# A change to a kernel

A Trainium2 kernel in raw Bass. Each change is traced through the code before it is run; then its result is given, and at the end why.

## The inputs

From the reference program:

~~~python
kernel_name = 'mk_decoder_postln_d1_seqx_r4_9ef18f'
~~~

The reference program's inputs, by name, type and shape:

~~~text
x: float32 [16, 128, 256]
ctx_1024: float32 [16, 128, 256]
L0_attn_wq_lin: float32 [256, 256]
L0_attn_bq_lin: float32 [256]
L0_attn_wk_lin: float32 [256, 256]
L0_attn_bk_lin: float32 [256]
L0_attn_wv_lin: float32 [256, 256]
L0_attn_bv_lin: float32 [256]
L0_attn_wq_loc: float32 [256, 256]
L0_attn_bq_loc: float32 [256]
L0_attn_wk_loc: float32 [256, 256]
L0_attn_bk_loc: float32 [256]
L0_attn_wv_loc: float32 [256, 256]
L0_attn_bv_loc: float32 [256]
L0_attn_wo: float32 [256, 256]
L0_attn_bo: float32 [256]
L0_attn_wg1: float32 [768, 256]
L0_attn_bg1: float32 [256]
L0_attn_wg2: float32 [256, 256]
L0_attn_bg2: float32 [256]
L0_attn_rel_bias: float32 [129, 16]
L0_attn_ln_g: float32 [256]
L0_attn_ln_b: float32 [256]
L0_xattn_Wq: float32 [256, 256]
L0_xattn_Wk: float32 [256, 256]
L0_xattn_Wv: float32 [256, 256]
L0_xattn_Wo: float32 [256, 256]
L0_ffn_router_weight: float32 [32, 256]
L0_ffn_router_bias: float32 [32]
L0_ffn_gate_w: float32 [32, 128, 256]
L0_ffn_up_w: float32 [32, 128, 256]
L0_ffn_down_w: float32 [32, 256, 128]
L0_ffn_shared_gate_w: float32 [256, 256]
L0_ffn_shared_up_w: float32 [256, 256]
L0_ffn_shared_down_w: float32 [256, 256]
~~~

## The kernel

This version passes the check below. Parts that the changes do not touch are left out, as marked.

~~~python
from contextlib import ExitStack
import concourse.bass as bass
import numpy as np
from concourse import mybir
F32 = mybir.dt.float32
F16 = mybir.dt.float16
BF16 = mybir.dt.bfloat16
ALU = mybir.AluOpType
ACT = mybir.ActivationFunctionType
AX_X = mybir.AxisListType.X
U32 = mybir.dt.uint32
P = 128
D = 256
KT = D // P
NB = 16
NH = 16
HD = D // NH
HALF = 32
NG = 4
GH = NH // NG
LN_EPS = 1e-5
NE = 32
NGRP = 4
EG = NE // NGRP
TOPK = 4
EI = 128
EW = 6 * EI
# ... lines 28 to 36 stand in the diff
BLOCKS = CAP // P
NDEST = NB * P * TOPK
RW = D + 2
PAD_DEST = 1 << 20
PAD = -3e38
TAKEN = 3e38
QK_SCALE = float(HD) ** -0.5
NEG = -1e30
TAB_STEPS = 20
RR = 3
FRONT, FRONT_X = 2, 3
C_KVLIN, C_VLOC, C_QLIN, C_QLOC, C_KLOC = 0, 512, 768, 1024, 1280
C_WG1, C_WG2, C_WO = 1536, 2304, 2560
W1COLS = 2816
C_XQ, C_XK, C_XV, C_XO = 0, 256, 512, 768
C_SG, C_SU, C_SD = 1024, 1280, 1536
# ... lines 53 to 68 left out
def wait(eng, sem, value):
    if not isinstance(value, int) or value > 0:
        eng.wait_ge(sem, value)
def live(n, count=NB):
    return 0 <= n < count
def pair_done(n):
    return live(n) and n % 2 == 1
def unrolled(lag, step, count=NB):
    for i in range(count + lag):
# ... lines 78 to 93 left out
def decoder_kernel(nc, x, ctx_t, wcat, vecs, rowvecs, rel_bias, consts, masks, experts, rbias_d, out):
    es = ExitStack()
    with es:
        def sb(name, shape, dt=F32, st=es):
            return st.enter_context(nc.sbuf_tensor(name, shape, dt))
        stage_sems = []
        def sem(name):
            stage_sems.append(nc.alloc_semaphore(name=name))
            return stage_sems[-1]
        banks = [es.enter_context(nc.psum_tensor(f"bank{i}", [P, 512], F32)) for i in range(8)]
        xs = sb("xs", [P, NB, D])
        hT = sb("hT", [P, NB, 2, KT, P], F16)
        w2_hi = sb("w2_hi", [P, KT, W2COLS], F16)
        w2_lo = sb("w2_lo", [P, KT, W2COLS], F16)
        ident = sb("ident", [P, P])
        par = sb("par", [P, 2 + GH])
        vec = sb("vec", [P, NVEC])
        neghalf = sb("neghalf", [P, 1])
        padrow = sb("padrow", [P, RW], U32)
        tri, ones, ident16 = sb("tri", [P, P]), sb("ones", [P, P]), sb("ident16", [P, P], F16)
        identb, pick_min = sb("identb", [P, P], BF16), sb("pick_min", [P, GH, P], BF16)
        tri16, ones16 = sb("tri16", [P, P], F16), sb("ones16", [P, P], F16)
        min_hl = sb("min_hl", [P, NG, P // NG], BF16)
        rbias, first, known = sb("rbias", [P, NE]), sb("first", [P, NE]), sb("known", [P, 1 + NE])
        dest_f = sb("dest_f", [P, NB, TOPK])
        front = sb("front", [P, FRONT_WORDS], F16)
        f_at = [0]
        def in_front(words):
            f_at[0] += words
            assert f_at[0] <= FRONT_WORDS
            return front[:, f_at[0] - words:f_at[0]]
        x1 = in_front(4 * D).rearrange("p (b s d) -> p b s d", b=2, s=2)
        x1T = in_front(4 * D).rearrange("p (b s k t) -> p b s k t", b=2, s=2, k=KT)
        cst = in_front(4 * D).bitcast(F32).rearrange("p (b k t) -> p b k t", b=2, k=KT)
        c_hi, c_lo, xq_hi, xq_lo = (in_front(2 * D).rearrange("p (b k t) -> p b k t", b=2, k=KT) for _ in range(4))
        xk_hi, xk_lo = (in_front(4 * D).rearrange("p (b k h t) -> p b k h t", b=2, k=KT, h=2) for _ in range(2))
# ... lines 130 to 140 stand in the diff
        chi_r, clo_r, x1hi_r, x1lo_r = sem("chi_r"), sem("clo_r"), sem("x1hi_r"), sem("x1lo_r")
        xkhi_r, xqhi_r = sem("xkhi_r"), sem("xqhi_r")
        front_filled = {u: sem(f"xps_{u}") for u in ("XT", "XPQ", "XPK", "XPV")}
        front_emptied = {u: sem(f"xrd_{u}") for u in ("XT", "XPQ", "XPK", "XPV")}
        front_room = {"XT": banks[5], "XPQ": banks[6], "XPK": banks[7], "XPV": banks[2]}
        ctx_tiles = ctx_t.rearrange("(k p) (b t) -> p k b t", p=P, t=P)
        lasting = len(stage_sems)
        x_in = [sem(f"x_in{c}") for c in range(4)]
        x_first = sem("x_first")
        const_in, rows_in = sem("const_in"), sem("rows_in")
        rel_in = sem("rel_in")
        w_in = [sem(f"w_in{c}") for c in range(WB)]
        w_hi_done = sem("w_hi_done")
        w_lo_done, w_lo_late = sem("w_lo_done"), sem("w_lo_late")
        parq_ready, bo_ready, bk_ready = sem("parq_ready"), sem("bo_ready"), sem("bk_ready")
        setup = sem("setup")
        halfbg_ready = sem("halfbg_ready")
        pad_set = sem("pad_set")
        with ExitStack() as st:
            def s1(name, shape, dt=F32):
                return sb(name, shape, dt, st)
# ... lines 162 to 166 left out
            rows = s1("rows", [P, 5 * D])
# ... lines 168 to 213 left out
            def wait_split(eng, c):
                if c >= NPROJ:
                    eng.wait_ge(w_lo_late, c - NPROJ + 1)
                else:
                    wait(eng, w_lo_done, c + 1)
# ... lines 219 to 255 left out
            with nc.Block() as block:
                @block.sync
                def _(sp):
# ... lines 259 to 266 left out
                    sp.dma_start(rows[:, 4 * D:5 * D], rowvecs[4 * D:5 * D].rearrange("(a n) -> a n", a=1).broadcast_to([P, D])).then_inc(const_in, 16)
                    sp.dma_start(xs[:, 1:4, :], x_tiles[:, 1:4, :]).then_inc(x_in[0], 16)
                    for c in range(3, NPROJ):
                        piece(c)
                    sp.dma_start(xs[:, 4:8, :], x_tiles[:, 4:8, :]).then_inc(x_in[1], 16)
                    sp.dma_start(rows[:, 0:4 * D], rowvecs[0:4 * D].rearrange("(a n) -> a n", a=1).broadcast_to([P, 4 * D])
                                 ).then_inc(rows_in, 16)
                    sp.dma_start(rel[:].rearrange("p g h k -> p (g h k)"), rel_bias).then_inc(rel_in, 16)
                    for c in range(NPROJ, len(W_PIECES)):
                        piece(c)
                        if c in (8, 10):
                            k = {8: 2, 10: 3}[c]
                            sp.dma_start(xs[:, 4 * k:4 * k + 4, :], x_tiles[:, 4 * k:4 * k + 4, :]).then_inc(x_in[k], 16)
                    for n in range(FRONT):
                        sp.dma_start(cst[:, n], ctx_tiles[:, :, n]).then_inc(ctx_in[n], 16)
                    sp.dma_start(tri[:], consts[:, P:2 * P]).then_inc(rc_in, 16)
                    sp.dma_start(known[:], consts[:, 2 * P + NE:2 * P + 2 * NE + 1]).then_inc(k_in, 16)
                    sp.dma_start(first[:], consts[:, 2 * P:2 * P + NE]).then_inc(rc_in, 16)
# ... lines 285 to 292 stand in the diff
                    pool.memset(padrow[:, D:D + 1], PAD_DEST).then_inc(pad_set, 1)
                    pool.memset(padrow[:].bitcast(F32)[:, D + 1:D + 2], 0.0).then_inc(pad_set, 1)
                    pool.memset(neghalf[:], -0.5).then_inc(setup, 1)
                    pool.memset(share[:], 2.0 / P).then_inc(setup, 1)
                    pool.memset(vlin[:, :, D:D + 1], 1.0).then_inc(setup, 1)
                    pool.memset(vloc_hi[:, :, :, HD:HD + 1], 1.0).then_inc(setup, 1)
                    pool.memset(vloc_lo[:, :, :, HD:HD + 1], 0.0).then_inc(setup, 1)
                    pool.wait_ge(setup, 5)
                    pool.memset(xv_heads[:, :, :, HD:HD + 1], 1.0).then_inc(front_set, 1)
                    pool.memset(xv[:, :, NH * (HD + 1):], 0.0).then_inc(front_set, 1)
                    pool.memset(ones[:], 1.0).then_inc(front_set, 1)
                    pool.memset(min_hl[:], 0.0).then_inc(front_set, 1)
                    def low_part(c):
                        t, col, width = W_PIECES[c]
                        pool.wait_ge(w_hi_done, c + 1)
                        cs = slice(col, col + width)
                        pool.tensor_tensor(w_parts[1][t][:, :, cs], wst[:, c % WB, :, 0:width], w_parts[0][t][:, :, cs], ALU.subtract
                                           ).then_inc(w_lo_late, 1)
                    def pow1(n):
                        if live(n):
# ... lines 313 to 315 left out
                            pool.tensor_scalar(vareps[:, s], mv[:, s, 1:2], LN_EPS, None, ALU.add).then_inc(ln_var, 1)
# ... lines 317 to 322 left out
                    def pow2(n):
                        if live(n):
# ... lines 325 to 327 left out
                            pool.tensor_scalar(vareps2[:, s], mv2[:, s, 1:2], 4 * LN_EPS, None, ALU.add).then_inc(ln2_var, 1)
# ... lines 329 to 336 left out
                    def mb(n):
                        if live(n):
# ... lines 339 to 342 left out
                            pool.tensor_tensor(mix[:, s], gt[:, s], lsum[:, s], ALU.add).then_inc(mixb, 1)
                    def ls(n):
                        if live(n):
# ... lines 346 to 349 left out
                            pool.tensor_tensor(lsum[:, s], lwTf[:, s, 0:2], lwTf[:, s, 2:4], ALU.add).then_inc(lsum_r, 1)
# ... lines 351 to 400 left out
                    def mhi(n):
                        if live(n):
# ... lines 403 to 406 left out
                            pool.tensor_tensor(mix_hi[:, s], gt[:, s], lsum[:, s], ALU.add).then_inc(mixhi_r, 1)
# ... lines 408 to 426 left out
                def _(act):
# ... lines 428 to 602 left out
                def _(dve):
# ... lines 604 to 612 left out
                    def halves(at, times, done):
                        some = slice(at, at + D)
                        dve.tensor_scalar(bo2[:, some], rows[:, 3 * D + at:4 * D + at], times, None, ALU.mult).then_inc(done, 1)
                        dve.wait_ge(done, 1)
                        dve.scalar_tensor_tensor(bo2[P // 2:, some], rows[P // 2:, 3 * D + at:4 * D + at], times, bo2[P // 2:, some],
# ... lines 618 to 628 left out
                    def kqa(n):
                        if live(n):
# ... lines 631 to 633 left out
                            dve.tensor_tensor(kq[:, n % 2, 0:D], room["PJ1"][:, 0:D], rows[:, 0:D], ALU.add).then_inc(emptied["PJ1"], 1)
                    def vlin_(n):
                        if live(n):
# ... lines 637 to 639 left out
                            dve.tensor_tensor(vlin[:, n % 2, 0:D], room["PJ1"][:, D:2 * D], rows[:, D:2 * D], ALU.add).then_inc(emptied["PJ1"], 1)
                    def vloc_(n):
                        if live(n):
# ... lines 643 to 645 left out
                            dve.tensor_tensor(vloc[:, n % 2], room["PJ2"][:, 0:D], rows[:, 2 * D:3 * D], ALU.add).then_inc(emptied["PJ2"], 1)
                    def kqb(n):
                        if live(n):
                            dve.wait_ge(filled["PJ3"], n + 1)
                            wait(dve, filled["NUM"], n - 1)
                            for k in range(KT):
                                dve.tensor_scalar(kq[:, n % 2, D + k * P:D + (k + 1) * P], room["PJ3"][:, k * P:(k + 1) * P],
                                                  vec[:, V_BQLIN + k:V_BQLIN + k + 1], None, ALU.add).then_inc(emptied["PJ3"], 1)
                    def kqr(n):
                        if live(n):
                            s = n % 2
                            dve.wait_ge(kq_ex, n + 1)
                            dve.scalar_tensor_tensor(kq[:, s], kq[:, s], 1.0, kq_exp[:, s], ALU.add, ALU.max).then_inc(kq_ready, 1)
                    def qlo(n):
                        if live(n):
# ... lines 661 to 663 left out
                            for k in range(KT):
                                dve.scalar_tensor_tensor(q_lo[:, s, k], room["PJ4"][:, k * P:(k + 1) * P], vec[:, V_BQLOC + k:V_BQLOC + k + 1],
                                                         q_hi[:, s, k], ALU.add, ALU.subtract).then_inc(emptied["PJ4"], 1)
# ... lines 667 to 674 left out
                    def maxes(n, g):
                        if live(n):
# ... lines 677 to 680 left out
                            for j in range(GH):
                                dve.tensor_tensor_reduce(
                                    out=sc[:, g, j], in0=sc_bank[g][:, j * P:(j + 1) * P], in1=rel[:, g, j],
                                    scale=-1.0, scalar=-NEG, op0=ALU.add, op1=ALU.min, accum_out=mn[:, n % 2, g, j:j + 1]
# ... lines 685 to 696 left out
                    def lw1(n):
                        if live(n):
# ... lines 699 to 701 left out
                            dve.tensor_tensor(lw[:, s, 1].rearrange("p (h d) -> p h d", h=NH), o_heads[:, :, 0:HD],
                                              rsum[:, s].unsqueeze(2).to_broadcast([P, NH, HD]), ALU.mult).then_inc(pv_rd, 1)
                    def lw0(n):
                        if live(n):
# ... lines 706 to 708 left out
                            dve.tensor_scalar(den[:, s], room["NUM"][:, D:D + 1], 1e-6, None, ALU.add).then_inc(den_r, 1)
# ... lines 710 to 715 left out
                    def yt_(n):
                        if live(n):
# ... lines 718 to 720 left out
                            dve.scalar_tensor_tensor(yt[:, s], xs[:, n], 4.0, room["WO"][:, 0:D], ALU.mult, ALU.add).then_inc(emptied["WO"], 1)
# ... lines 722 to 786 left out
                def _(pe):
# ... lines 788 to 790 left out
                    def scores(n):
                        if live(n):
# ... lines 793 to 797 left out
                            for m in range(KT):
                                for t, (qq, kk) in enumerate(((q_hi, k_hi), (q_hi, k_lo), (q_lo, k_hi))):
# ... lines 800 to 812 left out
                    def weighted(n, g):
                        if live(n):
# ... lines 815 to 819 left out
                            for j, h in enumerate(group_heads(g)):
                                for t, (pp, vv) in enumerate(((pT_hi, vloc_hi), (pT_hi, vloc_lo), (pT_lo, vloc_hi))):
# ... lines 822 to 1001 left out
                            k_proj(1)
                        numerator(i - 4)
        nc.all_engine_barrier()
        nc.clear_and_free_semaphores(stage_sems[lasting:])
        nc.all_engine_barrier()
        c = Shared()
        c.sem, c.banks, c.x_rows, c.y_rows = sem, banks, x_rows, y_rows
        c.xs, c.xT, c.w_hi, c.w_lo = xs, hT, w2_hi, w2_lo
        c.ident, c.par, c.neghalf = ident, par, neghalf
        c.tri, c.rbias, c.ones, c.first, c.ident16, c.known, c.k_in = tri, rbias, ones, first, ident16, known, k_in
        c.dest_f, c.rc_in, c.id16_r, c.front_set, c.ctx_in, c.ctx_tiles = dest_f, rc_in, id16_r, front_set, ctx_in, ctx_tiles
        c.chi_r, c.clo_r, c.x1hi_r, c.x1lo_r, c.xkhi_r, c.xqhi_r = chi_r, clo_r, x1hi_r, x1lo_r, xkhi_r, xqhi_r
        c.identb, c.pick_min, c.min_hl, c.idb_r = identb, pick_min, min_hl, idb_r
        c.tri16, c.ones16 = tri16, ones16
        c.front_filled, c.front_emptied, c.front = front_filled, front_emptied, front
        c.x1, c.x1T, c.cst, c.c_hi, c.c_lo, c.xq_hi, c.xq_lo, c.xk_hi, c.xk_lo = x1, x1T, cst, c_hi, c_lo, xq_hi, xq_lo, xk_hi, xk_lo
# ... lines 1018 to 1026 stand in the diff
def chain(eng, sem, per, n):
    done = [0]
    def link(instruction):
        done[0] += 1
        instruction.then_inc(sem, 1)
        eng.wait_ge(sem, per * n + done[0])
        assert done[0] <= per
    return link
def half(h, p, lag):
    return h + (p - lag) // 2
def cross_attention(nc, c, ctx_t, experts, consts, rbias_d, out):
    sem, banks, xs, w_hi, w_lo, ident, par, neghalf = c.sem, c.banks, c.xs, c.w_hi, c.w_lo, c.ident, c.par, c.neghalf
    ctx_tiles, rc_in, ctx_in, dest_f = c.ctx_tiles, c.rc_in, c.ctx_in, c.dest_f
    chi_r, clo_r, x1hi_r, x1lo_r, xkhi_r, xqhi_r = c.chi_r, c.clo_r, c.x1hi_r, c.x1lo_r, c.xkhi_r, c.xqhi_r
    min_hl, pick_min, identb = c.min_hl, c.pick_min, c.identb
    x1, x1T, cst, c_hi, c_lo = c.x1, c.x1T, c.cst, c.c_hi, c.c_lo
    xq_hi, xq_lo, xk_hi, xk_lo, xv, xv_heads = c.xq_hi, c.xq_lo, c.xk_hi, c.xk_lo, c.xv, c.xv_heads
    shared = c
    with ExitStack() as st:
        def s2(name, shape, dt=F32):
            return st.enter_context(nc.sbuf_tensor(name, shape, dt))
# ... lines 1048 to 1072 left out
        filled = {u: c.front_filled[u] if u in c.front_filled else sem(f"xps_{u}") for u in LAGS}
        emptied = {u: x2_ready if u == "XWO" else c.front_emptied[u] if u in c.front_emptied else sem(f"xrd_{u}") for u in LAGS}
        wait_turn = Turns(ORDERS, LAGS, {"XPK": 2}, emptied, {"SD": NCH}, {"CN": 2}).wait
        gate_ps, up_ps, tanh_r, gate_rd, up_rd = sem("gate_ps"), sem("up_ps"), sem("tanh_r"), sem("gate_rd"), sem("up_rd")
# ... lines 1077 to 1091 left out
        rows4 = s2("rows4", [P, RR, TOPK, RW], U32)
        slot_ix = s2("slot_ix", [P, NB, TOPK], U32)
# ... lines 1094 to 1127 left out
        place_step, slot_step, pay_step = sem("place_step"), sem("slot_step"), sem("pay_step")
        SCORE_STEPS, GROUP_STEPS, PICK_STEPS, MASK_STEPS, WEIGHT_STEPS = 3, 11, 5, 6, 5
        PLACE_STEPS, SLOT_STEPS, PAY_STEPS = 2, 5, 4
        with ExitStack() as until_tiles:
            def s2u(name, shape, dt=F32):
                return until_tiles.enter_context(nc.sbuf_tensor(name, shape, dt))
            pT = s2u("pT", [P, NG, GH, P])
            minT = s2u("minT", [P, P], BF16)
            oT = s2u("oT", [P, 4 * P])
            ao = s2u("ao", [P, 2, D])
            aT = s2u("aT", [P, 2, 2, KT, P], F16)
        layer = expert_layer(nc, c, st, consts, out)
        def pair(parts, piece, n):
            m, k = (slice(piece // KT, piece // KT + 1), piece % KT) if piece < 2 * KT else (slice(0, 2), KT)
            return parts[k][:, m, 2 * n * EI:(2 * n + 2) * EI]
        def arrived(piece):
# ... lines 1144 to 1158 stand in the diff
                def context(n):
                    if FRONT <= n < NB:
                        wait(sp, clo_r, n - 1)
                        sp.dma_start(cst[:, n % 2], ctx_tiles[:, :, n]).then_inc(ctx_in[n % 2], 16)
                def expert(n, k):
                    if live(n):
                        wait(sp, we_lo_done[k], len(PIECES[k]) * n)
                        sp.dma_start(east[:, k], experts[:, n, k]).then_inc(we_in[k], 16)
                def spread_rows(n):
                    if live(n):
                        q = n % RR
                        sp.wait_ge(xhl_lo, n + 1)
                        wait(sp, shared.scattered[q], 16 * TOPK * (n // RR))
                        sp.dma_start(rows4[:, q, :, 0:D], xhl[:, n % 4].bitcast(U32).rearrange("p s d -> p (s d)").unsqueeze(1).to_broadcast([P, TOPK, D])
                                     ).then_inc(spread[q], 16)
                for i in range(NB + 7):
                    context(i + 1)
# ... lines 1176 to 1184 stand in the diff
                    pool.memset(t, v).then_inc(ones_set, 1)
                def c_low(n):
                    if FRONT <= n < NB:
                        pool.wait_ge(chi_r, n + 1)
                        wait(pool, filled["XPK"], n - 1)
                        wait(pool, filled["XPV"], n - 1)
                        pool.tensor_tensor(c_lo[:, n % 2], cst[:, n % 2], c_hi[:, n % 2], ALU.subtract).then_inc(clo_r, 1)
                def we_low(n):
                    if live(n):
                        k = 0
                        for j, piece in enumerate(PIECES[k]):
                            pool.wait_ge(we_hi_done[k], len(PIECES[k]) * n + j + 1)
                            pool.tensor_tensor(pair(shared.we_lo, piece, n), arrived(piece), pair(shared.we_hi, piece, n), ALU.subtract
                                               ).then_inc(we_lo_done[k], 1)
                def pow_(n):
                    if live(n):
                        s = n % 2
                        pool.wait_ge(xln_mv, n + 1)
                        wait(pool, x2_ready, n - 1)
                        pool.tensor_scalar(xvar[:, s], xmv[:, s, 1:2], LN_EPS, None, ALU.add).then_inc(xln_var, 1)
                        pool.wait_ge(xln_var, n + 1)
                        pool.tensor_tensor(xrstd[:, s], xvar[:, s], neghalf[:], ALU.pow).then_inc(xln_rstd, 1)
                        pool.wait_ge(xln_rstd, n + 1)
                        pool.tensor_scalar(xshift[:, s], xmv[:, s, 0:1], xrstd[:, s], -1.0, ALU.mult, ALU.mult).then_inc(xln_shift, 1)
                def xhl_low(n):
                    if live(n):
                        pool.wait_ge(xhl_hi, n + 1)
                        pool.tensor_tensor(xhl[:, n % 4, 1], xs[:, n], xhl[:, n % 4, 0], ALU.subtract).then_inc(xhl_lo, 1)
                def scatter(n, k):
                    if live(n):
                        q = n % RR
                        if k == 0:
# ... lines 1217 to 1222 stand in the diff
                                pool.wait_ge(filled["CN"], NB // 2)
                        pool.indirect_dma_start(shared.x_rows, bass.IndirectOffsetOnAxis(ap=slot_ix[:, n, k:k + 1], axis=0),
                                                rows4[:, q, k], None).then_inc(shared.scattered[q], 16)
                for i in range(NB + 10):
                    pow_(i - 6)
                    if i > NB + 2:
                        xhl_low(i - 6)
                    scatter(i - 10, 2)
                    if i <= NB + 2:
                        xhl_low(i - 6)
                    scatter(i - 10, 3)
                    we_low(i - 4)
                    scatter(i - 9, 0)
                    c_low(i - 1)
                    scatter(i - 9, 1)
                layer.on_gpsimd(pool)
            @block.scalar
            def _(act):
# ... lines 1241 to 1251 left out
                def we_high(n, k):
                    if live(n):
                        act.wait_ge(we_in[k], 16 * (n + 1))
                        for piece in PIECES[k]:
                            act.activation(pair(shared.we_hi, piece, n), arrived(piece), ACT.Copy).then_inc(we_hi_done[k], 1)
# ... lines 1257 to 1304 left out
                def x2T_(n):
                    if live(n):
                        act.wait_ge(filled["TX"], n + 1)
                        act.activation(shared.xT[:, n], flipped("TX"), ACT.Copy).then_inc(emptied["TX"], 1)
# ... lines 1309 to 1344 left out
                layer.on_scalar(act)
            @block.vector
            def _(dve):
                dve.wait_ge(rc_in, 64)
                dve.wait_ge(ones_set, 4)
                dve.tensor_copy(shared.count[:], shared.first[:]).then_inc(count_set, 1)
# ... lines 1351 to 1384 left out
                def we_low(n):
                    if live(n):
                        k = 1
                        for j, piece in enumerate(PIECES[k]):
                            dve.wait_ge(we_hi_done[k], len(PIECES[k]) * n + j + 1)
                            dve.tensor_tensor(pair(shared.we_lo, piece, n), arrived(piece), pair(shared.we_hi, piece, n), ALU.subtract
# ... lines 1391 to 1396 left out
                def ao_(n):
                    if live(n):
                        dve.wait_ge(xpv_rec, n + 1)
                        wait(dve, filled["XT2"], n - 1)
                        dve.tensor_tensor(ao[:, n % 2].rearrange("p (h d) -> p h d", h=NH), o_heads[:, :, 0:HD],
                                          rsx[:, n % 2].unsqueeze(2).to_broadcast([P, NH, HD]), ALU.mult).then_inc(xpv_rd, 1)
# ... lines 1403 to 1411 left out
                def scores_(n):
                    if pair_done(n):
                        link = chain(dve, score_step, SCORE_STEPS, n // 2)
                        dve.wait_ge(emptied["LG"], n + 1)
                        link(dve.tensor_scalar(rt_e1[:], rt_e[:], 1.0, None, ALU.add))
                        link(dve.reciprocal(score[:], rt_e1[:]))
                        link(dve.tensor_tensor(sfc[:], score[:], shared.rbias[:].unsqueeze(1).to_broadcast([P, 2, NE]), ALU.add))
                def groups(n):
                    if pair_done(n):
# ... lines 1421 to 1425 left out
                        dve.tensor_tensor(gsum[:, :, 0:NGRP], g8[:, :, :, 0], g8[:, :, :, 1], ALU.add).then_inc(group_step, 1)
# ... lines 1427 to 1430 left out
                def picks(n):
                    if pair_done(n):
# ... lines 1433 to 1438 left out
                        for s in range(2):
                            dve.scalar_tensor_tensor(cand[:, s, 0:NE].rearrange("p (g e) -> p g e", g=NGRP),
                                                     gout[:, s, 0:NGRP].unsqueeze(2).to_broadcast([P, NGRP, EG]), TAKEN,
# ... lines 1442 to 1456 left out
                def weights(n):
                    if pair_done(n):
# ... lines 1459 to 1461 left out
                        link(dve.tensor_reduce(wsum[:], wraw[:], AX_X, ALU.add))
                        link(dve.tensor_scalar(wsum[:], wsum[:], 1e-20, None, ALU.add))
                        link(dve.reciprocal(winv[:], wsum[:]))
                        link(dve.scalar_tensor_tensor(wt[:], wraw[:], ROUTE_SCALE, winv[:].unsqueeze(2).to_broadcast([P, 2, NE]), ALU.mult, ALU.mult))
                def places(n):
                    if pair_done(n):
                        link = chain(dve, place_step, PLACE_STEPS, n // 2)
                        dve.wait_ge(filled["CN"], n // 2 + 1)
                        link(dve.tensor_tensor(slots[:], counts_bank(n)[:, 0:2 * NE].rearrange("p (s e) -> p s e", s=2),
                                               shared.count[:].unsqueeze(1).to_broadcast([P, 2, NE]), ALU.add))
                        dve.tensor_tensor(shared.count[:], counts_bank(n)[:, 2 * NE:3 * NE], shared.count[:], ALU.add).then_inc(emptied["CN"], 1)
                        link(dve.tensor_tensor(ykey[:], slots[:], selc[:], ALU.mult))
                        dve.wait_ge(emptied["CN"], n // 2 + 1)
                def slots_(n):
                    if pair_done(n):
# ... lines 1477 to 1480 left out
                        dve.tensor_scalar(slot_ix[:, n - 1:n + 1], y8[:, :, 0:TOPK], -1.0, None, ALU.add).then_inc(slot_step, 1)
                        for b in (n - 1, n):
                            wait(dve, shared.scattered[b % RR], 16 * TOPK * (b // RR))
                            dve.tensor_copy(rows4[:, b % RR, :, D:D + 1], dest_f[:, b].unsqueeze(2)).then_inc(slot_step, 1)
                def payload(n):
                    if pair_done(n):
                        start = PAY_STEPS * (n // 2)
                        dve.tensor_tensor(wpick[:], ykey[:].unsqueeze(2).to_broadcast([P, 2, TOPK, NE]),
                                          y8[:, :, 0:TOPK].unsqueeze(3).to_broadcast([P, 2, TOPK, NE]), ALU.is_equal).then_inc(pay_step, 1)
                        dve.wait_ge(pay_step, start + 1)
                        dve.tensor_tensor(wpick[:], wpick[:], wt[:].unsqueeze(2).to_broadcast([P, 2, TOPK, NE]), ALU.mult).then_inc(pay_step, 1)
                        dve.wait_ge(pay_step, start + 2)
                        for s, b in ((0, n - 1), (1, n)):
                            dve.tensor_reduce(rows4[:, b % RR].bitcast(F32)[:, :, D + 1], wpick[:, s], AX_X, ALU.add).then_inc(pay_step, 1)
                def sh_mult(n):
                    if live(n, NCH):
                        dve.wait_ge(tanh_r, n + 1)
                        dve.scalar_tensor_tensor(shid, shid, 1.0, GATE_BANK[n % 2][:], ALU.add, ALU.mult).then_inc(gate_rd, 1)
                        dve.wait_ge(up_ps, n + 1)
# ... lines 1500 to 1507 left out
                def sh_add(n):
                    if live(n, NCH):
                        dve.wait_ge(filled["SD"], n + 1)
                        dve.tensor_tensor(xs[:, 2 * n:2 * n + 2], room["SD"][:].rearrange("p (b d) -> p b d", b=2), xs[:, 2 * n:2 * n + 2], ALU.add
# ... lines 1512 to 1525 left out
                    places(i - 7)
                    sh_low(i - FIRST_SH - 1)
                    slots_(i - 7)
                    payload(i - 7)
                    scores_(i - 6)
                    groups(i - 6)
                    picks(i - 6)
                    chosen(i - 6)
                    we_low(i - 6)
                    st(i - 5)
                    x1T_low(i)
                for i in range(NB + 3, NB + 11):
                    rsx_(i - 5)
                    ao_(i - 5)
                    if i == NB + 3:
                        sh_mult(1)
# ... lines 1542 to 1549 stand in the diff
                    if i > NB + 3:
                        sh_mult(i - FIRST_SH - 1)
                    if i != NB + 5:
                        sh_add(i - FIRST_SH - 2)
                        sh_low(i - FIRST_SH - 1)
                    if i < NB + 5:
                        we_low(i - 6)
                    scores_(i - 6)
                    groups(i - 6)
                    picks(i - 6)
                    chosen(i - 6)
                    if i == NB + 5:
                        sh_add(i - FIRST_SH - 2)
                        sh_low(i - FIRST_SH - 1)
                    if i == NB + 6:
                        we_low(NB - 1)
                    if i == NB + 7:
                        layer.count_tiles(dve)
                    if i == NB + 8:
                        layer.add_up_tiles(dve)
                    if i == NB + 9:
                        layer.tables(dve)
                layer.on_vector(dve)
            @block.tensor
            def _(pe):
                pe.wait_ge(shared.front_set, 4)
                pe.wait_ge(rc_in, 64)
                pe.wait_ge(shared.id16_r, 1)
                pe.wait_ge(shared.idb_r, 3 + GH)
                W = (w_hi, w_lo)
                C = (c_hi, c_lo)
                def products(u, lhs, rhs, tiles, width, first=True):
                    for m in range(tiles):
                        t = 0
                        for x_, y_ in ((0, 0), (0, 1), (1, 0)):
                            for k in range(KT):
                                last = pe.matmul(room[u][:, m * width:(m + 1) * width], lhs(x_, k, m), rhs(y_, k, m),
                                                 start=first and t == 0, stop=t == 5)
                                t += 1
                    last.then_inc(filled[u], 1)
                def flip(u, source):
                    for part in range(2):
                        for k in range(KT):
                            last = pe.transpose(flipped(u)[:, part, k], source[:, part, k * P:(k + 1) * P], shared.ident16[:])
# ... lines 1594 to 1616 left out
                def scores(n, groups):
                    if live(n):
# ... lines 1619 to 1623 left out
                        for m in range(KT):
                            for t, (qq, kk) in enumerate(PRODUCTS):
# ... lines 1626 to 1636 left out
                def scores_T(n, groups):
                    if live(n):
# ... lines 1639 to 1642 left out
                        for m in range(KT):
                            for b in range(2):
                                at = slice((2 * m + b) * P, (2 * m + b + 1) * P)
                                for t, (qq, kk) in enumerate(PRODUCTS):
                                    for j in groups:
                                        r = slice(32 * j, 32 * j + 32)
                                        pe.matmul(scT_bank[j][:, at], kk[r, s, m, b], qq[r, s, m], start=t == 0, stop=False)
                                for j in groups:
                                    r = slice(32 * j, 32 * j + 32)
                                    done = pe.matmul(scT_bank[j][:, at], pick_min[r, 2 * m + b], minT[r], start=False, stop=True)
# ... lines 1653 to 1687 left out
                def out_proj(n):
                    if live(n):
# ... lines 1690 to 1695 left out
                        products("XWO", lambda s, k, m: aT[:, n % 2, s, k], lambda s, k, m: W[s][:, k, C_XO:C_XO + D], 1, D, first=False)
# ... lines 1697 to 1701 left out
                def logits(n):
                    if live(n):
# ... lines 1704 to 1706 left out
                        for x_, y_ in ((0, 0), (0, 1), (1, 0)):
                            for k in range(KT):
                                last = pe.matmul(room["LG"][:, 0:NE], shared.xT[:, n, x_, k], W[y_][:, k, C_RT:C_RT + NE], start=t == 0, stop=t == 5)
                                t += 1
                        last.then_inc(filled["LG"], 1)
                def counts(n):
                    if pair_done(n):
# ... lines 1714 to 1720 left out
                        for at, parts in ((0, ((shared.tri16, 0),)), (NE, ((shared.tri16, 1), (shared.ones16, 0))), (2 * NE, ((shared.ones16, 0), (shared.ones16, 1)))):
                            for t, (sums, b) in enumerate(parts):
                                done = pe.matmul(CN[:, at:at + NE], sums[:], selc[:, b], start=t == 0, stop=t == len(parts) - 1)
                        done.then_inc(filled["CN"], 1)
                def sh_in(n):
                    if live(n, NCH):
# ... lines 1727 to 1737 left out
                        for bank, col, ps in ((GATE_BANK[n % 2], C_SG, gate_ps), (UP_BANK[n % 2], C_SU, up_ps)):
                            for m in range(KT):
                                t = 0
                                for x_, y_ in ((0, 0), (1, 0), (0, 1)):
                                    for k in range(KT):
                                        done = pe.matmul(bank[:, m * 2 * P:(m + 1) * 2 * P].rearrange("p (b t) -> p b t", b=2),
                                                         W[x_][:, k, col + m * P:col + (m + 1) * P], shared.xT[:, 2 * n:2 * n + 2, y_, k],
# ... lines 1745 to 1777 left out
                for done, count in ((emptied["CN"], NB // 2), (emptied["LG"], NB), (gate_rd, NCH), (up_rd, NCH)):
                    pe.wait_ge(done, count)
# ... lines 1780 to 1783 left out
                layer.on_tensor(pe, lambda bank: bank is room["SD"] and pe.wait_ge(emptied["SD"], NCH))
def expert_layer(nc, c, st, consts, out):
    sem, banks, xs, W, ident, neghalf = c.sem, c.banks, c.xs, (c.w_hi, c.w_lo), c.ident, c.neghalf
# ... lines 1787 to 1797 left out
    def s3(name, shape, dt=F32):
        return st.enter_context(nc.sbuf_tensor(name, shape, dt))
# ... lines 1800 to 1807 left out
    after = s3("after", [P, NE])
# ... lines 1809 to 1813 left out
    tile_e = s3("tile_e", [P, P], U32)
    tile_row = s3("tile_row", [P, P], U32)
    with ExitStack() as before_tail:
        def s3t(name, shape, dt=F32):
            return before_tail.enter_context(nc.sbuf_tensor(name, shape, dt))
        ix = s3t("ix", [P, IX, 1], U32)
# ... lines 1820 to 1825 left out
    words = c.xT[:].rearrange("p n s k t -> p (n s k t)").bitcast(U32)
    xg = words[:, 0:G * RW].rearrange("p (g w) -> p g w", g=G)
# ... lines 1828 to 1842 left out
    y_in = [sem(f"y_in{k}") for k in range(YS)]
    ya_r, yb_r, ysum_ps, fshift_r = sem("ya_r"), sem("yb_r"), sem("ysum_ps"), sem("fshift_r")
    f_stat, f_mv, f_var, f_rstd, fin_r = sem("f_stat"), sem("f_mv"), sem("f_var"), sem("f_rstd"), sem("fin_r")
    sent = [sem(f"sent{k}") for k in range(4)]
    TAB_BANK = banks[4]
    GT_BANK = [b[:].bitcast(F16)[:, 0:2 * D].rearrange("p (s k t) -> p s k t", s=2, k=KT) for b in banks[5:8]]
    TR_BANK = [b[:, D:D + P] for b in banks[5:8]]
    GU_BANK, DN_BANK = banks[0:3], banks[3:5]
    SUM_BANK = banks[0:4]
    def xg_word(dt, q, w):
        return xg[:, q, D + w:D + w + 1].bitcast(dt)
    ix_r = sem("ix_r")
    tr_ps = sem("tr_ps")
    def by_expert(n):
        return live(n, NE)
    def by_table(n):
# ... lines 1859 to 1874 stand in the diff
                _, rows = nc.values_load_multi_w_load_instructions(
                    tile_row[0:1, n - NE:n - NE + REGS], engines=[mybir.EngineType.SP], min_val=0, max_val=NE * CAP,
                    skip_runtime_bounds_check_because="the table's rows are at most NE * CAP")
            if n < G:
                read_up_to((4 * RW * (n + 1) - 1) // (2 * 2 * KT * P))
            if by_expert(n - G):
                sp.wait_ge(yo_r, n - G + 1)
            elif by_table(n - G):
                sp.wait_ge(eh_r, n - G + 1)
                sp.wait_ge(ix_r, n - G + 1)
            sp.dma_start(xg[:, n % G], c.x_rows[bass.ds(rows[n % REGS] if n >= NE else rows[n], P), :]).then_inc(gathered[n % G], 16)
        for q in range(YO):
            sp.wait_ge(stored[q], 16 * len(range(q, NT, YO)))
        for n in range(NB):
            wait(sp, ya_r, n - YS + 1)
            wait(sp, yb_r, n - YS + 1)
            sp.dma_start(yg[:, n % YS], c.y_rows[n * P * TOPK:(n + 1) * P * TOPK, :].rearrange("(p k) d -> p (k d)", k=TOPK)
                         ).then_inc(y_in[n % YS], 16)
        for p in range(4):
            sp.wait_ge(sent[p], 16 * NB // 4)
    def on_gpsimd(pool):
        for n in range(NT):
            pool.wait_ge(ix_r, n + 1)
            pool.wait_ge(yo_r, n + 1)
            pool.indirect_dma_start(c.y_rows, bass.IndirectOffsetOnAxis(ap=ix[:, n % IX], axis=0),
                                    yo[:, n % YO], None, bounds_check=NDEST - 1, oob_is_err=False).then_inc(stored[n % YO], 16)
        def final(i, p, h):
            n = i
            if live(n):
                pool.wait_ge(y_in[n % YS], 16 * (n // YS + 1))
                wait(pool, ysum_ps, n - 1)
                pool.tensor_tensor(ya[:, n % 2], yg[:, n % YS, 0:D], yg[:, n % YS, D:2 * D], ALU.add).then_inc(ya_r, 1)
# ... lines 1907 to 1944 left out
    def count_tiles(dve):
        table_step.append(chain(dve, tab_step, TAB_STEPS, 0))
        link = table_step[0]
        link(dve.tensor_tensor(cnt[:], c.count[:], c.first[:], ALU.subtract))
# ... lines 1949 to 1951 left out
        link(dve.tensor_tensor(over[:], cnt[:].unsqueeze(2).to_broadcast([P, NE, NB - 1]),
                               thr[:].unsqueeze(1).to_broadcast([P, NE, NB - 1]), ALU.is_gt))
        link(dve.tensor_reduce(ntile[:], over[:], AX_X, ALU.add))
    def add_up_tiles(dve):
# ... lines 1956 to 1959 left out
        while reach < NE:
            link(dve.tensor_tensor(cums[:, b, PADC:], cums[:, a, PADC:], cums[:, a, PADC - reach:PADC + NE - reach], ALU.add))
            a, b = b, a
            reach *= 2
    def tables(dve):
        link, a = table_step[0], 1
        link(dve.tensor_scalar(after[:], cums[:, a, PADC:], place, None, ALU.is_le))
        link(dve.tensor_reduce(owner[:], after[:], AX_X, ALU.add))
        link(dve.scalar_tensor_tensor(taken[:], after[:], 1.0, ntile[:], ALU.mult, ALU.mult, accum_out=used[:]))
        link(dve.scalar_tensor_tensor(block[:], owner[:], float(BLOCKS), place, ALU.mult, ALU.add))
        link(dve.tensor_tensor(block[:], block[:], used[:], ALU.subtract))
        link(dve.tensor_scalar(block[:], block[:], 1.0, float(NE * BLOCKS), ALU.add, ALU.min))
# ... lines 1972 to 1974 left out
    def on_vector(dve):
        def tile(i, s, h):
# ... lines 1977 to 1988 left out
            if live(n, NT):
                dve.wait_ge(gathered[n % G], 16 * (n // G + 1))
                dve.tensor_copy(ix[:, n % IX], xg_word(U32, n % G, 0)).then_inc(ix_r, 1)
# ... lines 1992 to 2009 left out
        def final(i, p, h):
            n = i
            if live(n):
                dve.wait_ge(y_in[n % YS], 16 * (n // YS + 1))
                wait(dve, ysum_ps, n - 1)
                dve.tensor_tensor(yb[:, n % 2], yg[:, n % YS, 2 * D:3 * D], yg[:, n % YS, 3 * D:4 * D], ALU.add).then_inc(yb_r, 1)
            n = i - 1
            if live(n):
# ... lines 2018 to 2026 left out
                dve.tensor_scalar(fvar[:, q], fmv[:, n % 4, 1:2], LN_EPS, None, ALU.add).then_inc(f_var, 1)
# ... lines 2028 to 2033 left out
    def on_tensor(pe, shared_done):
# ... lines 2035 to 2044 left out
        def tile(i, s, h):
# ... lines 2046 to 2049 left out
            if live(n, NT):
                if n == NE:
                    pe.wait_ge(tab_ready, 2)
                if n >= NE and n % REGS == 0:
                    _, values = nc.values_load_multi_w_load_instructions(
                        tile_e[0:1, n - NE:n - NE + REGS], engines=[mybir.EngineType.PE], min_val=0, max_val=(NE - 1) * EI,
                        skip_runtime_bounds_check_because="the table's values are at most (NE - 1) * EI")
# ... lines 2057 to 2062 left out
                if by_expert(n):
                    products(GU_BANK[n % len(GU_BANK)], lambda s_, k, m: E[s_][k][:, m, bass.ds(e, EI)], lambda s_, k, m: gT[:, n % U, s_, k], 2, P
                             ).then_inc(gu_ps, 1)
                else:
                    t = 0
                    for x_, y_ in ((0, 0), (1, 0), (0, 1)):
                        for k in range(KT):
                            done = pe.matmul(GU_BANK[n % len(GU_BANK)][:, 0:2 * EI].rearrange("p (m w) -> p m w", m=2), gT[:, n % U, x_, k],
                                             E[y_][k][:, :, bass.ds(e, EI)], start=t == 0, stop=t == 5)
# ... lines 2072 to 2088 left out
            for n in due(i, L_DN):
# ... lines 2090 to 2095 left out
                for t, (x_, y_) in enumerate(((0, 0), (1, 0), (0, 1))):
                    done = pe.matmul(DN_BANK[n % 2][:, 0:D].rearrange("p (h w) -> p h w", h=2), H[x_][:, n % U], E[y_][KT][:, :, bass.ds(e, EI)],
# ... lines 2098 to 2107 left out
    layer = Shared()
    layer.on_sync, layer.on_gpsimd, layer.on_scalar, layer.on_vector, layer.on_tensor = on_sync, on_gpsimd, on_scalar, on_vector, on_tensor
    layer.count_tiles, layer.add_up_tiles, layer.tables = count_tiles, add_up_tiles, tables
    return layer
def kernel(**inp):
# ... lines 2113 to 2117 left out
    aps = {n: nc.dram_tensor(f"in_{n}", v.shape, mybir.dt.from_np(v.dtype), kind="ExternalInput").ap() for n, v in arrays.items()}
    out = nc.dram_tensor("out", (NB, P, D), F32, kind="ExternalOutput").ap()
# ... lines 2120 to 2122 left out
def host_arrays(a):
# ... lines 2124 to 2141 left out
    first_row = np.arange(NE, dtype=np.float32) * CAP
# ... lines 2143 to 2152 left out
~~~

## The check

Each version is built for the chip and then run in the instruction-level simulator with its race detector on. The run must end, and the outputs must be finite and agree with the reference within bounds. A version can fail by a data race, a semaphore race, a deadlock, NaN or inf, wrong values, a read of memory that it has not written, or a refusal by the build. The simulator fills memory that was never written with NaN and refuses most reads of bytes that still belong to an earlier tile.

## Change 1, to the kernel above

~~~diff
--- before.py
+++ after.py
@@ -28,9 +28,6 @@
 PIECES = ((0, 1, 2), (3, 4))
 NCH = NB // 2
 FIRST_SH = 17
-PAD_GROUPS = 4
-LATE_PADS = {8: (16, 24), 15: (24, 32)}
-PAD_PARTS = 16
 ROUTE_SCALE = 2.5
 NT = NE + NB * TOPK - 1
 CAP = NB * P + P
@@ -130,11 +127,10 @@
         xv = in_front(4 * VROW).bitcast(F32).rearrange("p (b w) -> p b w", b=2)
         xv_heads = xv[:, :, 0:NH * (HD + 1)].rearrange("p b (h d) -> p b h d", h=NH)
         x_rows = nc.dram_tensor("x_rows", ((NE * BLOCKS + 1) * P, RW), U32, kind="Internal").ap()
-        pad_block = nc.dram_tensor("pad_block", (P, RW), U32, kind="Internal").ap()
         y_rows = nc.dram_tensor("y_rows", (NDEST, D), F32, kind="Internal").ap()
         x_tiles = x.rearrange("b p d -> p b d")
         w_tiles = wcat.rearrange("(k p) c -> p k c", p=P)
-        padded = sem("padded")
+        padded = [sem(f"padded{k}") for k in range(2)]
         idb_r = sem("idb_r")
         rc_in, k_in, id16_r, front_set = sem("rc_in"), sem("k_in"), sem("id16_r"), sem("front_set")
         ctx_in = [sem(f"ctx_in{k}") for k in range(2)]
@@ -285,8 +281,12 @@
                     sp.dma_start(dest_f[:].rearrange("p n k -> p (n k)"), consts[:, 2 * P + 2 * NE + 1:]).then_inc(rc_in, 16)
                     sp.dma_start(rbias[:], rbias_d.rearrange("(a n) -> a n", a=1).broadcast_to([P, NE])).then_inc(rc_in, 16)
                     sp.wait_ge(pad_set, 3)
-                    sp.dma_start(pad_block, padrow[:]).then_inc(padded, 16)
-                    sp.dma_start(x_rows[NE * CAP:NE * CAP + P, :], padrow[:]).then_inc(padded, 16)
+                    sp.dma_start(x_rows[NE * CAP:NE * CAP + P, :], padrow[:]).then_inc(padded[1], 16)
+                    for e in range(NE):
+                        if e > 0:
+                            sp.wait_ge(padded[e % 2], 16 * ((e + 1) // 2))
+                        sp.dma_start(x_rows[e * CAP:e * CAP + NB * P, :].rearrange("(p t) w -> p t w", t=NB),
+                                     padrow[:].unsqueeze(1).to_broadcast([P, NB, RW])).then_inc(padded[e % 2], 16)
                 @block.gpsimd
                 def _(pool):
                     pool.memset(padrow[:, 0:D], 0).then_inc(pad_set, 1)
@@ -1018,9 +1018,8 @@
         c.xv, c.xv_heads = xv, xv_heads
         c.we_hi, c.we_lo = ([sb(f"{name}{j}", [P, 2, NE * EI], F16) for j in range(KT + 1)] for name in ("we_hi", "we_lo"))
         c.count = sb("count", [P, NE])
-        c.pad_block, c.padded = pad_block, padded
+        c.padded = padded
         c.scattered = [sem(f"scattered{k}") for k in range(RR)]
-        c.fill_row, c.fill_r, c.filled = sb("fill_row", [P, NE], U32), sem("fill_r"), [sem(f"filled{k}") for k in range(PAD_GROUPS)]
         cross_attention(nc, c, ctx_t, experts, consts, rbias_d, out)
 class Shared:
     pass
@@ -1144,15 +1143,6 @@
             k = int(piece >= len(PIECES[0]))
             at = 2 * EI * (piece - k * len(PIECES[0]))
             return east[:, k, at:at + 2 * EI * (1 + piece // 4)].rearrange("p (h w) -> p h w", w=2 * EI)
-        def pad_rows(eng, kind, first, end):
-            eng.wait_ge(shared.fill_r, 1)
-            eng.wait_ge(shared.padded, 32)
-            _, rows = nc.values_load_multi_w_load_instructions(
-                shared.fill_row[0:1, first:end], engines=[kind], min_val=0, max_val=NE * CAP - P,
-                skip_runtime_bounds_check_because="an expert's rows start at a multiple of CAP and are at most CAP - P")
-            for e, v in enumerate(rows, first):
-                eng.dma_start(shared.x_rows[bass.ds(v, P), :].rearrange("(a b) w -> a (b w)", a=PAD_PARTS),
-                              shared.pad_block.rearrange("(a b) w -> a (b w)", a=PAD_PARTS)).then_inc(shared.filled[e * PAD_GROUPS // NE], 16)
         with nc.Block() as block:
             @block.sync
             def _(sp):
@@ -1176,9 +1166,7 @@
                     spread_rows(i - 7)
                     expert(i - 5, 1)
                     expert(i - 2, 0)
-                pad_rows(sp, mybir.EngineType.SP, 0, 16)
-                layer.on_sync(sp, lambda batch: sp.wait_ge(up_ps, min(batch, NB - 1) // 2 + 1),
-                              lambda first, end: pad_rows(sp, mybir.EngineType.SP, first, end))
+                layer.on_sync(sp, lambda batch: sp.wait_ge(up_ps, min(batch, NB - 1) // 2 + 1))
             @block.gpsimd
             def _(pool):
                 for t, v in ((gsum[:, :, NGRP:], PAD), (grep[:], PAD), (cand[:, :, NE:], PAD), (crep[:], PAD)):
@@ -1217,6 +1205,9 @@
                             pool.wait_ge(spread[q], 16 * (n // RR + 1))
                             pool.wait_ge(slot_step, SLOT_STEPS * (n // 2 + 1))
                             pool.wait_ge(pay_step, PAY_STEPS * (n // 2 + 1))
+                            if n == 0:
+                                pool.wait_ge(shared.padded[0], 16 * NE // 2)
+                                pool.wait_ge(shared.padded[1], 16 * (NE // 2 + 1))
                             if n == NB - 4:
                                 pool.wait_ge(emptied["LG"], NB)
                             if n == NB - 3:
@@ -1542,8 +1533,6 @@
                     aT_low(i - 5)
                     weights(i - 7)
                     places(i - 7)
-                    if i == NB + 6:
-                        dve.tensor_scalar(shared.fill_row[:], shared.count[:], -1.0, None, ALU.add).then_inc(shared.fill_r, 1)
                     st(i - 5)
                     slots_(i - 7)
                     payload(i - 7)
@@ -1859,16 +1848,13 @@
         return NE <= n < NT
     def due(i, lags):
         return [n for n, mine in ((i - lags[0], by_expert), (i - lags[1], by_table)) if mine(n)]
-    def on_sync(sp, read_up_to, pad_rows):
+    def on_sync(sp, read_up_to):
         for q in range(RR):
             sp.wait_ge(c.scattered[q], 16 * TOPK * len(range(q, NB, RR)))
-        sp.wait_ge(c.padded, 32)
+        sp.wait_ge(c.padded[0], 16 * NE // 2)
+        sp.wait_ge(c.padded[1], 16 * (NE // 2 + 1))
         rows = [e * CAP for e in range(NE)]
         for n in range(NT):
-            if n in LATE_PADS:
-                pad_rows(*LATE_PADS[n])
-            if n < NE and n % (NE // PAD_GROUPS) == 0:
-                sp.wait_ge(c.filled[n * PAD_GROUPS // NE], 16 * NE // PAD_GROUPS)
             if n == NE:
                 sp.wait_ge(tab_ready, 2)
             if n >= NE and n % REGS == 0:
~~~

### Trace

1. Hunks in order.
 - Constants: `PAD_GROUPS`, `LATE_PADS`, `PAD_PARTS` go.
 - DRAM and semaphores: `pad_block` goes, and `padded` becomes a list of two.
 - Stage-one SP: one tail block write, then 32 writes of 2048 rows each from `padrow` into `x_rows`.
 - Shared: `fill_row`, `fill_r`, `c.filled` and `c.pad_block` go.
 - `pad_rows` goes, with its calls and its parameter to `on_sync`.
 - Pool: two waits on `padded` at the first scatter.
 - DVE: the `fill_row` instruction at i == NB + 6 goes.
 - `on_sync`: waits on both `padded`, and no late pads or `filled` waits.

2. Counts on `padded`.
 - The tail DMA gives `padded[1]` 16. e=0 has no wait and gives `padded[0]` 16.
 - e=1 waits `padded[1]` >= 16*(2//2)=16, then adds to 32. e=2 waits `padded[0]` >= 16*(3//2)=16, adding to 32.
 - e=3 waits `padded[1]` >= 32, adding to 48. A middle trip, e=16, waits `padded[0]` >= 16*8=128. Eight DMAs (e=0..14 even) have given exactly 128.
 - e=30 waits `padded[0]` >= 240 and ends at 256. e=31 waits `padded[1]` >= 256 and ends at 272.
 - The final waits are 16*32//2=256 and 16*17=272, so they match.

3. Can two in-flight DMAs share one semaphore here? The Trainium skill's DMA page warns that increments of two such DMAs mix, so a wait can pass early. Each wait above equals everything issued earlier on that semaphore, so only one DMA per semaphore is in flight at a time. The tail write and e=0 overlap, but on different semaphores. No partial sum can satisfy a wait.

4. Are these semaphores cleared between stages? `padded = [sem(f"padded{k}") for k in range(2)]` stands before `lasting = len(stage_sems)`. The clear takes `stage_sems[lasting:]`, so both are kept. e=30 and e=31 may still be in flight over the barrier, which harms nothing. `pad_set` is cleared, but SP waits for 3 before its first pad DMA, and the printed memsets of `padrow` give exactly three increments.

5. Is the source intact while the DMAs run? `padrow` is allocated with the outer `es`, not in the stage-one stack, so stage-two buffers do not take its bytes. Its words 0:D, D and D+1 are all set before SP goes on. RW = D+2 = 258, so no word is unwritten.

6. Shapes. The destination `x_rows[e * CAP:e * CAP + NB * P, :]` is 2048 rows, viewed as [128,16,258] with row = 16p + t. The source is `padrow[:].unsqueeze(1).to_broadcast([P, NB, RW])`, also [128,16,258]. The source steps partitions only in dim 0, and a repeated source is allowed. Each destination element is named once. Both dtypes are U32, so the HWDGE casts nothing. Run count: 128*16=2048 over 16 engines is 128 each, far below 65,535.

7. Do the pads cover all that is read? CAP = 2048+128 = 2176 and BLOCKS = 17, so rows e*CAP+2048 to e*CAP+2175 are never written now. Does a gather reach them?
 - Gathers with n < 32 read e*CAP to e*CAP+127, which is covered.
 - Table tiles use `block = owner*BLOCKS + place - used`, then +1 and a minimum with NE*BLOCKS. `over` has NB - 1 = 15 thresholds per expert, so `ntile` is at most 15.
 - The offset inside an expert is then 0..14, plus 1 gives 1..15. The last block is 15, rows 1920..2047, which is covered.
 - With owner = 32 the value is at least 544 and is clipped to 544, row 544*128 = 69632 = NE*CAP, the tail block. It is written by the first pad DMA and lies inside the (NE*BLOCKS+1)*P rows.
 - The threshold values are left out, as they are the passing code's and unchanged. An expert gets a token at most once, so 2048 rows suffice for scatters as well.
 - The spare 128 rows existed for a pad starting at the end of an expert's tokens, and that pad is gone.

8. Can a pad overwrite a scattered row? The order is now reversed: pads first, scatters later. `scatter(0, 0)` is the first indirect DMA, reached at i = 9. `scatter(i - 10, 2)` and `scatter(i - 10, 3)` are not live before i = 10. Under k == 0, n == 0 the pool queue waits 256 and 272, both full totals, before `indirect_dma_start`. Later scatters follow on the same sequencer, so all of them are issued after every pad has landed.

9. Do the gathers see both? SP waits `c.scattered[q]` for all batches, then 256 and 272, before any gather. For q=0 the scatter count is 16*4*6=384, with q=1 and q=2 at 320. The removed `filled` waits covered only the dynamic fills, which no longer exist. The dynamic gathers also come after these waits.

10. Did `fill_r` or `filled` order anything else? Gathers write `xg`, which overlays `xT`. `read_up_to` stays and waits `up_ps` for the shared expert's reads. The logits reads are closed by the full `scattered` wait: pool waited `emptied["LG"]` at NB before scatter(NB - 4, 0). So the overlay does not rely on the fill.

11. DVE neighbours of the removed instruction. `places` updates `shared.count` and increments `emptied["CN"]`, then ends with `dve.wait_ge(emptied["CN"], n // 2 + 1)`. `count_tiles` at i == NB + 7 reads `c.count` after that wait. No stale same-engine read opens.

12. Does the pool wait form a cycle? Every pad DMA is issued by SP in stage one and needs only `pad_set` and earlier pads. Nothing in stage one waits on later SP work, since the loop is last in SP's block. Stage two adds no producer. The cost is about 67 MB of writes, so time grows but progress is certain.

13. Names. `on_sync(sp, read_up_to)` is called with one lambda. Printed uses of `pad_block`, `fill_row` and `PAD_GROUPS` are all gone, and each use of `padded` is indexed. SBUF use shrinks and semaphores drop by a few. The left-out lines cannot be checked for a stray use.

14. Weighing. The riskiest new access is the scatter over already padded rows, closed by the two pool waits at n == 0. Next is the unpadded last block per expert, closed by the 15-threshold bound on `ntile`. No fault was found on any engine, so the forecast is that the version passes, only slower.

Verdict before the run: it passes the check (chance of passing: 93 in 100).

### Result

The version passed the check.

## Why change 1 passed

A near version failed with a semaphore race:

~~~text
SemaphoreRace: SP (I-108) waits for semaphore $100 padded >= 32, which can be met by SP (I-102) (incremented it to 32) and also by SP (I-106) (incremented it to 64): on hardware the wait may pass after either.
~~~

From that version to this one:

~~~diff
--- before.py
+++ after.py
@@ -131,5 +131,5 @@
         x_tiles = x.rearrange("b p d -> p b d")
         w_tiles = wcat.rearrange("(k p) c -> p k c", p=P)
-        padded = sem("padded")
+        padded = [sem(f"padded{k}") for k in range(2)]
         idb_r = sem("idb_r")
         rc_in, k_in, id16_r, front_set = sem("rc_in"), sem("k_in"), sem("id16_r"), sem("front_set")
@@ -282,9 +282,10 @@
                     sp.dma_start(rbias[:], rbias_d.rearrange("(a n) -> a n", a=1).broadcast_to([P, NE])).then_inc(rc_in, 16)
                     sp.wait_ge(pad_set, 3)
-                    sp.dma_start(x_rows[NE * CAP:NE * CAP + P, :], padrow[:]).then_inc(padded, 16)
+                    sp.dma_start(x_rows[NE * CAP:NE * CAP + P, :], padrow[:]).then_inc(padded[1], 16)
                     for e in range(NE):
-                        sp.wait_ge(padded, 16 * max(e - 1, 1))
+                        if e > 0:
+                            sp.wait_ge(padded[e % 2], 16 * ((e + 1) // 2))
                         sp.dma_start(x_rows[e * CAP:e * CAP + NB * P, :].rearrange("(p t) w -> p t w", t=NB),
-                                     padrow[:].unsqueeze(1).to_broadcast([P, NB, RW])).then_inc(padded, 16)
+                                     padrow[:].unsqueeze(1).to_broadcast([P, NB, RW])).then_inc(padded[e % 2], 16)
                 @block.gpsimd
                 def _(pool):
@@ -1206,5 +1207,6 @@
                             pool.wait_ge(pay_step, PAY_STEPS * (n // 2 + 1))
                             if n == 0:
-                                pool.wait_ge(shared.padded, 16 * (NE + 1))
+                                pool.wait_ge(shared.padded[0], 16 * NE // 2)
+                                pool.wait_ge(shared.padded[1], 16 * (NE // 2 + 1))
                             if n == NB - 4:
                                 pool.wait_ge(emptied["LG"], NB)
@@ -1850,5 +1852,6 @@
         for q in range(RR):
             sp.wait_ge(c.scattered[q], 16 * TOPK * len(range(q, NB, RR)))
-        sp.wait_ge(c.padded, 16 * (NE + 1))
+        sp.wait_ge(c.padded[0], 16 * NE // 2)
+        sp.wait_ge(c.padded[1], 16 * (NE // 2 + 1))
         rows = [e * CAP for e in range(NE)]
         for n in range(NT):
~~~

The pads are 33 writes issued from SP with up to two in flight, and the 31 waits between them and the four final waits (two on the pool queue, two on SP) depend on counting them. That count is where the version could most easily have broken.

The near version used one `padded` and waited `16 * max(e - 1, 1)`. At e = 3 that asks for 32, while the tail write and e = 0, 1, 2 can bring the count to 64. The message names this: `padded >= 32` can be met by I-102 (to 32) and also by I-106 (to 64). From the issue order these are likely the writes of e = 0 and e = 2. The DMA page of the Trainium skill gives the rule: engines finish independently, so two DMAs in flight on one semaphore can fill each other's count.

The passing version alternates two semaphores. `sp.wait_ge(padded[e % 2], 16 * ((e + 1) // 2))` equals everything issued before on that semaphore: e = 1 waits 16, e = 2 waits 16, e = 3 waits 32, e = 31 waits 256. Two writes may still overlap, but on different semaphores.

Before the first scatter the pool waits 256 and 272, both full totals, so no pad can land on a scattered row. SP waits the same totals before gathering.

On a chip. No chip run of this version is shown, and a pass in the simulator leaves that open.

The trace in hindsight. The forecast was right. Steps 2 and 3 decided it: they recount to 256 on `padded[0]` and 272 on `padded[1]`, with one DMA at a time on each. Step 8 closes the order of pads before scatters. Step 7 rests in part on left-out lines, the thresholds and the definition of `place`; its printed bound, 15 thresholds and so block 15 ending at row 2047, recounts correctly. Step 13 leaves stray uses in left-out lines open. The pass settles both for the simulated inputs. The slowdown named in steps 12 and 14 is not run as a timing.

To carry over. Where DMAs are pipelined on shared semaphores, check that each wait counts all increments issued so far on that semaphore, or that each one it leaves out is ordered after those it counts; where a wait must count only one of two DMAs in flight with no such order between them, each needs its own semaphore.
